# A change to a kernel

A Trainium2 kernel in raw Bass. Each change is traced through the code before it is run; then its result is given, and at the end why.

## The inputs

From the reference program:

~~~python
kernel_name = 'mk_decoder_postln_d2_seqx_r8_b80cb1'
~~~

The reference program's inputs, by name, type and shape:

~~~text
x: float32 [8, 128, 256]
ctx_2048: float32 [8, 128, 256]
L0_attn_qkv_w: float32 [768, 256]
L0_attn_qkv_b: float32 [768]
L0_attn_gate_w: float32 [256, 256]
L0_attn_gate_b: float32 [256]
L0_attn_proj_w: float32 [256, 256]
L0_attn_proj_b: float32 [256]
L0_attn_norm_w: float32 [256]
L0_xattn_ssm_kernel: float32 [16, 256]
L0_xattn_D: float32 [16]
L0_ffn_gate_weight: float32 [8, 256]
L0_ffn_gate_up_weights: float32 [8, 352, 256]
L0_ffn_down_weights: float32 [8, 256, 176]
L0_ffn_shared_gate_up: float32 [704, 256]
L0_ffn_shared_down: float32 [256, 352]
L1_attn_Wq: float32 [256, 2048]
L1_attn_bq: float32 [2048]
L1_attn_Wk: float32 [256, 128]
L1_attn_bk: float32 [128]
L1_attn_Wv: float32 [256, 128]
L1_attn_bv: float32 [128]
L1_attn_Wo: float32 [2048, 256]
L1_attn_bo: float32 [256]
L1_xattn_Wq: float32 [256, 256]
L1_xattn_Wk: float32 [256, 256]
L1_xattn_Wv: float32 [256, 256]
L1_ffn_Wr: float32 [256, 1]
L1_ffn_br: float32 [1]
L1_ffn_W1: float32 [256, 1024]
L1_ffn_b1: float32 [1024]
L1_ffn_W2: float32 [1024, 256]
L1_ffn_b2: float32 [256]
~~~

## The kernel

This version passes the check below. Parts that the changes do not touch are left out, as marked.

~~~python
from contextlib import ExitStack
import numpy as np
import concourse.bass as bass
from concourse import mybir
ALU = mybir.AluOpType
ACT = mybir.ActivationFunctionType
AX = mybir.AxisListType
F32 = mybir.dt.float32
BF16 = mybir.dt.bfloat16
U32 = mybir.dt.uint32
I32 = mybir.dt.int32
P = 128
B, T, C = 8, 128, 256
KC = C // P
PAIRS = B // 2
LN_EPS = 1e-5
RMS_EPS = 1e-6
QMAX = 127.0
TINY = 1e-5
ROUND = 12582912.0
H0, D0 = 16, 16
HS, DS = 16, 8
NE, FE = 8, 176
# ... lines 24 to 27 left out
H2, D2 = 32, 8
DFF = 1024
NFF = DFF // P
# ... lines 31 to 37 stand in the diff
for _name, _width in CONSTS.items():
    CONST_AT[_name] = (_at, _at + _width)
    _at += _width
NCONST = _at
def build(nc, a):
    ctx = ExitStack()
    with ctx:
        def sb(name, shape, dt=F32):
            return ctx.enter_context(nc.sbuf_tensor(name, shape, dt))
        def sem(name):
            return ctx.enter_context(nc.semaphore(name))
# ... lines 49 to 51 left out
        def bank(p, k):
            return PS[:, 4 * p + k, :]
        X = sb("X", [P, B, C])
        const = sb("const", [P, NCONST])
        ident_bf = sb("ident_bf", [P, P], BF16)
# ... lines 57 to 62 left out
        qkv_sign = signs[:, 0:KC * 3 * C // 2].bitcast(BF16).rearrange("p (k n) -> p k n", k=KC)
        proj_sign = signs[:, KC * 3 * C // 2:].bitcast(BF16).rearrange("p (k n) -> p k n", k=KC)
        CT = sb("CT", [P, 2, KC, P])
        proj_b = CT[:, 0, :, :].rearrange("p k t -> p (k t)")
        norm_w = CT[:, 1, :, :].rearrange("p k t -> p (k t)")
# ... lines 68 to 71 left out
        qkv_b = down[:, B * C:B * C + 3 * C]
        big = sb("big", [P, 2 * B * HS * DS * DS])
        Y = big[:, :].rearrange("p (l b n) -> p l b n", l=2, b=B)
# ... lines 75 to 92 left out
        Xc = sb("Xc", [P, 2, C])
        R = sb("R", [P, 2, C])
        XT = sb("XT", [P, 2, KC, P])
        WK = [sb(f"WK{i}", [P, 2, 2048]) for i in range(4)]
        xq = sb("xq", [P, 2, C], BF16)
        xqT = sb("xqT", [P, 2, KC, P], BF16)
        st = sb("st", [P, 2, 6])
# ... lines 100 to 105 stand in the diff
        rec = sb("rec", [P, 2, 64])
        msq = sb("msq", [P, 2, 64])
        rms = sb("rms", [P, 2, 64])
        wsc = sb("wsc", [P, 4])
        d_skip = sb("d_skip", [P, HS])
        lg = sb("lg", [P, 2, NE])
# ... lines 112 to 118 left out
        def cst(name, n=None):
            lo, hi = CONST_AT[name]
            return const[:, lo:hi if n is None else lo + n]
        ident = cst("ident")
        ones = cst("ones")
        const_in = sem("const_in")
        w0_in, w1_in, w2_in, w3_in, w4_in, w5_in = (sem(f"w{i}_in") for i in range(6))
        bf_made = sem("bf_made")
        pads_clear = sem("pads_clear")
        w_abs, w_abs_sum, w_scaled, w_signed = (sem(n) for n in ("w_abs", "w_abs_sum", "w_scaled", "w_signed"))
# ... lines 129 to 140 stand in the diff
            "E": "xT xT_sb qkv sq pad qkT qkT_sb s exp oT oT_sb o",
            "F": "rest logit diag row rank keep ew esum w pick gath gath_sb up gelu down ol pickT pickT_sb back resid stats rstd out",
        }
        S = {f"{stage}_{n}": sem(f"{stage}_{n}") for stage, text in names.items() for n in text.split()}
        def nth(j, p, per=1, k=1, before=0):
            return j * (2 * per) + (p * per + k + before)
        def staggered(eng, turn):
            turn((0, 0), None)
            turn((0, 1), (0, 0))
            with eng.Fori(1, PAIRS) as j:
# ... lines 151 to 156 stand in the diff
             "pick": w[:, 2048:3072].rearrange("p (b n) -> p b n", b=B),
             "pickT": w[:, 3072:4096].rearrange("p (b n) -> p b n", b=B)}
        w = WK[1][:, :, :].rearrange("p a b -> p (a b)")
        F["R"] = w[:, 0:2048].rearrange("p (b n) -> p b n", b=B)
# ... lines 161 to 169 left out
        HEADS_A_TURN = HS // PAIRS
# ... lines 171 to 173 left out
        def head(j, c, before=0):
# ... lines 175 to 180 left out
        def qk_products(eng, p, half):
            qkv = WK[0][:, p, 0:3 * C].rearrange("p (n h d) -> p n h d", n=3, h=H0)
            hs = slice(half * H0 // 2, (half + 1) * H0 // 2)
            return eng.tensor_tensor(WK[1 + half][:, p, :].rearrange("p (h g d) -> p h g d", h=H0 // 2, g=H0),
                                     qkv[:, 0, hs, :].unsqueeze(2).broadcast_to([P, H0 // 2, H0, D0]),
                                     qkv[:, 1, :, :].unsqueeze(1).broadcast_to([P, H0 // 2, H0, D0]), ALU.mult)
        def pv_products(eng, p, half):
            e = probs(p).rearrange("p (h g) -> p h g", h=H0)
            v = WK[0][:, p, 2 * C:3 * C].rearrange("p (g d) -> p d g", g=H0)
            hs = slice(half * H0 // 2, (half + 1) * H0 // 2)
# ... lines 191 to 196 stand in the diff
            return WK[2][:, p, i * 512:(i + 1) * 512]
        late2 = gu_w[:, :, :].rearrange("p k n -> p (k n)")
        def ET(p, i):
# ... lines 200 to 206 left out
        def _(sp):
            sp.dma_start(const[:, :], a["const"]).then_inc(const_in, 16)
            sp.dma_start(ctxT, a["ctxT"]).then_inc(const_in, 16)
            sp.dma_start(d_skip[:, :], rows("d_skip", HS)).then_inc(const_in, 16)
            for dst, src in ((qkv_w, a["qkv_w"]), (proj_w, a["proj_w"]),
                             (qkv_b, rows("qkv_b", 3 * C)), (proj_b, rows("proj_b", C)),
                             (norm_w, rows("norm_w", C))):
                sp.dma_start(dst, src).then_inc(w0_in, 16)
            for p in range(2):
                sp.sem_inc(x_free[p], 1)
            for s in range(5):
                if s == 1:
                    for dst, src in ((gu_w[:, :, :], a["gu_w"]), (w2, a["w2"])):
                        sp.dma_start(dst, src).then_inc(w2_in, 16)
                    sp.wait_ge(S["A_deq"], B)
                    sp.wait_ge(conv_kv, HS)
                    sp.dma_start(down_w, a["down_w"]).then_inc(w2_in, 16)
                if s == 2:
                    sp.wait_ge(S["B_g"], 2 * B)
                    for dst, src in ((wq, a["wq"]), (wkv, a["wkv"]), (wo, a["wo"]), (bq, rows("bq", H1 * D1)),
                                     (bkv, rows("bkv", 2 * D1)), (bo, rows("bo", C))):
                        sp.dma_start(dst, src).then_inc(w3_in, 16)
                    for dst, src in ((xwq, a["xwq"]), (xwkv, a["xwkv"])):
                        sp.dma_start(dst, src).then_inc(w4_in, 16)
                    for dst, src in ((wr, rows("wr", C)), (br, rows("br", 1)), (b1, a["b1"]),
                                     (w1, a["w1"]), (b2, rows("b2", C))):
                        sp.dma_start(dst, src).then_inc(w5_in, 16)
                with sp.Fori(PAIRS * s + 1, PAIRS * (s + 1) + 1) as n:
                    for p in range(2):
                        b = n * 2 + (p - 2 * PAIRS * s - 2)
                        if s:
                            sp.wait_ge(normed, n * 2 + (p - 2 * PAIRS * s - 2 + 1 + B * (s - 1) + 2))
                            src = X[:, b, :]
                        else:
# ... lines 241 to 248 stand in the diff
                        if s == 4:
                            sp.wait_ge(S["E_qkv"], n * 2 + (p - 2 * PAIRS * s - 2 + 1))
                            sp.dma_start(CT[:, p, :, :], a["ctxT"][:, b, :, :]).then_inc(ctx_in[p], 16)
            for b in range(B):
                sp.wait_ge(S["F_out"], b + 1)
                sp.dma_start(a["out"][b, :, :], X[:, b, :]).then_inc(S["F_rest"], 16)
# ... lines 255 to 261 stand in the diff
                pool.drain()
                pool.tensor_tensor(rstd[:, p, :], ve[:, p, :], cst("minus_half", 1), ALU.pow)
                pool.drain()
                pool.tensor_scalar(R[:, p, :], R[:, p, :], mv[:, p, 0:1], rstd[:, p, :], ALU.subtract, ALU.mult)
                pool.drain()
                pool.tensor_copy(X[:, j * 2 + p, :], R[:, p, :]).then_inc(normed, 1)
            pool.wait_ge(const_in, 48)
            def conv_heads(j, cs):
                for c in cs:
# ... lines 271 to 293 stand in the diff
                    pool.wait_ge(S["C_dl"], nth(*new))
                    pool.tensor_tensor(ex[:, p, :], cst("euler"), dl[:, p, :], ALU.pow).then_inc(S["C_ex"], 1)
                if old:
                    norm_tail(*old, 2)
            staggered(pool, turn)
            def rotate_half(j, p):
                q = WK[0][:, p, :].rearrange("p (h t d) -> p h t d", h=H1, t=2)
                o = WK[1][:, p, :].rearrange("p (h t d) -> p h t d", h=H1, t=2)
                sin = cst("sin").rearrange("p (t d) -> p t d", t=2)
                for i in range(4):
                    pool.wait_ge(S["D_qb"], nth(j, p, 4, i + 1))
                    hs = slice(4 * i, 4 * i + 4)
# ... lines 306 to 309 left out
            def divide(j, p):
                e = WK[1][:, p, :].rearrange("p (h k) -> p h k", h=H1)
                for i in range(4):
                    hs = slice(4 * i, 4 * i + 4)
# ... lines 314 to 316 left out
            def turn(new, old):
                if old:
                    divide(*old)
                if new:
                    rotate_half(*new)
                if old:
                    norm_tail(*old, 3)
# ... lines 324 to 328 left out
            pool.tensor_scalar(F["ve"], F["mv"][:, :, 1], LN_EPS, None, ALU.add)
            pool.drain()
            pool.tensor_tensor(F["rstd"], F["ve"], cst("minus_half", B), ALU.pow).then_inc(S["F_rstd"], 1)
        @block.vector
        def _(dve):
            def ln_stats(j, p, s):
                dve.drain()
                dve.bn_stats(st[:, p, :], R[:, p, :])
                dve.drain()
# ... lines 338 to 344 stand in the diff
                dve.drain()
                dve.reciprocal(sm[:, p, 3:4], sm[:, p, scale:scale + 1])
                dve.tensor_scalar(sm[:, p, scale + 1:scale + 2], sm[:, p, scale:scale + 1], wsc[:, wcol:wcol + 1],
                                  1.0 / QMAX, ALU.mult, ALU.mult)
# ... lines 349 to 355 stand in the diff
            dve.tensor_copy(causal_bf[:, :], cst("causal")).then_inc(bf_made, 1)
            dve.wait_ge(w0_in, 80)
            dve.tensor_reduce(wsc[:, 0:1], qkv_w, AX.XY, ALU.add, apply_absolute_value=True)
            dve.tensor_reduce(wsc[:, 1:2], proj_w, AX.XY, ALU.add, apply_absolute_value=True).then_inc(w_abs, 1)
            dve.wait_ge(w_abs_sum, 1)
            dve.tensor_scalar(wsc[:, 2:3], bank(1, 3)[:, 0:1], 1.0 / (3 * C * C), TINY, ALU.mult, ALU.max)
            dve.tensor_scalar(wsc[:, 3:4], bank(1, 3)[:, 1:2], 1.0 / (C * C), TINY, ALU.mult, ALU.max)
            dve.drain()
            def conv_taps(j, cs):
                for c in cs:
# ... lines 366 to 443 stand in the diff
                return bank(p, e % 4)[:, n - 2 * FE:n]
            def route(j, p):
                dve.wait_ge(S["C_gu"], nth(j, p, NU, 1))
# ... lines 447 to 450 left out
                dve.tensor_scalar(dl[:, p, :], lg[:, p, :], top[:, p, 0:1], None, ALU.subtract).then_inc(S["C_dl"], 1)
# ... lines 452 to 460 left out
                dve.tensor_copy(R[:, p, :], Xc[:, p, :]).then_inc(x_free[p], 1)
# ... lines 462 to 478 left out
            def residual(j, p):
                dve.wait_ge(S["C_y"], nth(j, p))
                dve.tensor_tensor(R[:, p, :], bank(p, 0)[:, 0:C], R[:, p, :], ALU.add)
                ln_stats(j, p, 2)
            def turn(new, old):
                if new:
                    route(*new)
                if old:
                    residual(*old)
                if new:
                    activate(*new)
            staggered(dve, turn)
            dve.wait_ge(w3_in, 96)
            def bias(j, p):
# ... lines 493 to 495 left out
                sin = cst("sin")
                dve.wait_ge(S["D_kv"], nth(j, p))
                dve.tensor_tensor(k, bank(p, 0)[:, 0:2 * D1], bkv, ALU.add).then_inc(S["D_kvb"], 1)
# ... lines 499 to 506 left out
                dve.tensor_tensor(R[:, p, :], Xc[:, p, :], bo, ALU.add).then_inc(x_free[p], 1)
                for i in range(4):
                    dve.wait_ge(S["D_q"], nth(j, p, 4, i + 1))
                    dve.tensor_tensor(q[:, i * 512:(i + 1) * 512], bank(p, (i + 1) % 4), bq[:, i * 512:(i + 1) * 512],
                                      ALU.add).then_inc(S["D_qb"], 1)
# ... lines 512 to 519 left out
            def row_max(j, p):
                for i in range(4):
                    hs = slice(4 * i, 4 * i + 4)
# ... lines 523 to 526 left out
            def one_over_sum(j, p):
                for i in range(4):
                    hs = slice(4 * i, 4 * i + 4)
# ... lines 530 to 539 left out
            def residual(j, p):
                dve.wait_ge(S["D_y"], nth(j, p))
                dve.tensor_tensor(R[:, p, :], bank(p, 1)[:, 0:C], R[:, p, :], ALU.add)
                ln_stats(j, p, 3)
            def turn(new, old):
# ... lines 545 to 591 left out
            def residual(j, p):
                dve.wait_ge(S["E_o"], nth(j, p))
                o = PS[:, 4 * p + 2:4 * p + 4, :].rearrange("p k (h d) -> p (k h) d", d=PAD)
                dve.reciprocal(rec[:, p, 0:H2], o[:, :, D2])
                dve.drain()
                att = WK[3][:, p, H2 * PAD:H2 * PAD + C]
                dve.tensor_tensor(att.rearrange("p (h d) -> p h d", d=D2), o[:, :, 0:D2],
                                  rec[:, p, 0:H2].unsqueeze(2).broadcast_to([P, H2, D2]), ALU.mult)
                dve.drain()
                dve.tensor_tensor(R[:, p, :], R[:, p, :], att, ALU.add)
                ln_stats(j, p, 4)
            def turn(new, old):
                if new:
                    normalise_qk(*new)
                if old:
                    residual(*old)
            staggered(dve, turn)
            dve.wait_ge(w5_in, 80)
            for b in range(B):
                dve.wait_ge(normed, 2 + 4 * B + b + 1)
# ... lines 612 to 630 left out
            dve.tensor_tensor(F["e"], F["logit"], F["max"], ALU.subtract).then_inc(S["F_rank"], 1)
# ... lines 632 to 642 left out
            dve.tensor_tensor(F["e"], F["e"], F["keep"], ALU.mult).then_inc(S["F_keep"], 1)
# ... lines 644 to 647 left out
            dve.tensor_scalar(F["R"], X[:, :, :], 2.0, None, ALU.mult)
# ... lines 649 to 652 left out
            dve.tensor_tensor(F["ol"], PS[:, 6, 0:C], b2, ALU.add).then_inc(S["F_ol"], 1)
            for b in range(B):
                dve.wait_ge(S["F_back"], b + 1)
                dve.scalar_tensor_tensor(F["R"][:, b, :], PS[:, b % 4, 0:C], F["w"][:, b:b + 1],
                                         F["R"][:, b, :], ALU.mult, ALU.add)
# ... lines 658 to 660 left out
                dve.bn_aggr(F["mv"][:, b, :], F["st"][:, b, :]).then_inc(S["F_stats"], 1)
            dve.wait_ge(S["F_rstd"], 1)
            for b in range(B):
                dve.tensor_scalar(X[:, b, :], F["R"][:, b, :], F["mv"][:, b, 0:1], F["rstd"][:, b:b + 1],
                                  ALU.subtract, ALU.mult).then_inc(S["F_out"], 1)
        @block.scalar
        def _(act):
# ... lines 668 to 673 stand in the diff
                        act.wait_ge(conv_half if l == 0 else conv_mm, head(j, c, before=2 * l))
                        copy(Y[:, l, :, :].rearrange("p b (h n) -> p b h n", h=HS)[:, :, j * HEADS_A_TURN + c, :],
                             bank(l, 3).rearrange("p (b n) -> p b n", b=B)).then_inc(conv_out, 1)
# ... lines 677 to 694 stand in the diff
            NU = NE + 1
            def silu(j, p, units):
# ... lines 697 to 710 left out
            def turn(new, old):
                if new:
                    xt_copy(*new, "C")
                if old:
                    copy_aT(*old)
                if new:
                    act.wait_ge(S["C_dl"], nth(*new))
                    silu(*new, range(NU))
            staggered(act, turn)
            def copy_kT(j, p):
                act.wait_ge(S["D_qkT"], nth(j, p, 5, 1))
                copy(WK[3][:, p, 512:512 + P], bank(p, 0)[:, 0:P]).then_inc(S["D_qkT_sb"], 1)
            def copy_qT(j, p):
                for i in range(4):
                    act.wait_ge(S["D_qkT"], nth(j, p, 5, i + 2))
                    copy(WK[2][:, p, i * 512:(i + 1) * 512], bank(p, (i + 1) % 4)).then_inc(S["D_qkT_sb"], 1)
# ... lines 727 to 735 left out
            def copy_pT(j, p):
                for i in range(2):
                    act.wait_ge(S["D_pT"], nth(j, p, 4, i + 1))
                    copy(PT3(p, i), bank(p, i + 1)).then_inc(S["D_pT_sa"], 1)
            def copy_o(j, p):
                for i in range(2):
                    act.wait_ge(S["D_o"], nth(j, p, 4, i + 1))
                    copy(WK[0][:, p, i * 512:(i + 1) * 512], bank(p, i + 1)).then_inc(S["D_o_sa"], 1)
            def turn(new, old):
                if new:
                    xt_copy(*new, "D")
                if old:
                    exponentials(*old)
                if old:
                    copy_pT(*old)
                if new:
                    copy_kT(*new)
                if old:
                    copy_o(*old)
                if new:
                    copy_qT(*new)
            staggered(act, turn)
            act.wait_ge(pads_clear, 1)
            def squares(j, p):
                act.wait_ge(S["E_qkv"], nth(j, p, before=2))
# ... lines 761 to 768 left out
            def exponentials(j, p, rd):
                for n in range(4 * rd, 4 * rd + 4):
                    act.wait_ge(S["E_s"], nth(j, p, 8, n + 1))
                    act.activation(WK[1 + n // 4][:, p, (n % 4) * 512:(n % 4 + 1) * 512], bank(p, n % 4), ACT.Exp,
                                   scale=D2 ** -0.5).then_inc(S["E_exp"], 1)
            def copy_oT(j, p):
                for i in range(2):
                    act.wait_ge(S["E_oT"], nth(j, p, 2, i + 1))
                    copy(OT(p)[:, i * 512:(i + 1) * 512], bank(p, i)).then_inc(S["E_oT_sb"], 1)
            def turn(new, old):
                if new:
                    xt_copy(*new, "E")
                if old:
                    exponentials(*old, 0)
                if new:
                    squares(*new)
                if old:
                    exponentials(*old, 1)
                if new:
                    copy_qkT(*new)
                if old:
                    copy_oT(*old)
# ... lines 791 to 798 left out
            for f in range(NFF):
                act.wait_ge(S["F_up"], f + 1)
                act.activation(F["hid"][:, f, :], PS[:, f % 4, 0:P], ACT.Gelu,
                               bias=b1[:, f:f + 1]).then_inc(S["F_gelu"], 1)
        @block.tensor
        def _(pe):
            def turn_x(j, p, s, stage):
                pe.wait_ge(x_in[p], j * 16 + (s * 64 + 16))
                for k in range(KC):
                    last = pe.transpose(bank(p, 0)[:, k * P:(k + 1) * P], Xc[:, p, k * P:(k + 1) * P], ident)
                last.then_inc(S[f"{stage}_xT"], 1)
            pe.sem_inc(conv_mm, 2)
            pe.sem_inc(S["E_qkv"], 2)
# ... lines 812 to 815 left out
            def conv_heads(j, cs):
                for c in cs:
                    near, far = toep[:, c % 2, 0:P], toep[:, c % 2, P:2 * P]
                    pe.wait_ge(conv_w, head(j, c))
                    pe.wait_ge(conv_kv, head(j, c))
                    pe.wait_ge(conv_out, j * (2 * HEADS_A_TURN) + (2 * c + 1))
                    pe.matmul(bank(0, 3), near, conv_kv_tile(c, 0), start=True, stop=True).then_inc(conv_half, 1)
                    pe.wait_ge(conv_out, j * (2 * HEADS_A_TURN) + (2 * c + 2))
# ... lines 824 to 872 stand in the diff
                for e in units:
                    lo = NE + e * 2 * FE if e else 0
                    hi = NE + (e + 1) * 2 * FE
# ... lines 876 to 903 left out
            def turn(new, old):
                if new:
                    pe.wait_ge(stats, nth(new[0] - 1, new[1], before=2 * B))
                    turn_x(*new, 2, "C")
                if old:
                    transpose_act(*old)
                if new:
                    pe.wait_ge(S["C_xT_sb"], nth(*new))
                    gates(*new, (0,))
                if old:
                    project_down(*old)
                if new:
                    gates(*new, range(1, NE))
                    shared_gates(*new)
# ... lines 918 to 924 left out
            def queries(j, p):
                pe.wait_ge(stats, nth(j - 1, p, before=3 * B))
# ... lines 927 to 933 left out
            def transpose_k(j, p):
                pe.wait_ge(S["D_qb"], nth(j, p, 4, 4))
                pe.transpose(bank(p, 0)[:, 0:P], WK[3][:, p, 0:D1], ident).then_inc(S["D_qkT"], 1)
# ... lines 937 to 966 left out
            def project(j, p):
                for i in range(4):
                    pe.wait_ge(S["D_o_sa" if i < 2 else "D_o_sv"], nth(j, p, 2, i % 2 + 1))
                    for h in range(4 * i, 4 * i + 4):
                        last = pe.matmul(bank(p, 1)[:, 0:C], WK[0][:, p, h * T:(h + 1) * T], wo[:, h, :],
                                         start=(h == 0), stop=(h == H1 - 1))
                last.then_inc(S["D_y"], 1)
            def turn(new, old):
# ... lines 975 to 1035 left out
            def turn(new, old):
# ... lines 1037 to 1087 left out
def constants():
    c = np.zeros((P, NCONST), np.float32)
    def put(name, value):
        c[:, CONST_AT[name][0]:CONST_AT[name][1]] = value
# ... lines 1092 to 1096 left out
    put("causal", np.where(t[None, :] <= t[:, None], 0.0, -1e30))
    inv_freq = (1.0 / np.float32(10000.0) ** (np.arange(0, D1, 2, dtype=np.float32) / np.float32(D1))).astype(np.float32)
    ang = (t.astype(np.float32)[:, None] * inv_freq[None, :]).astype(np.float32)
    put("cos", np.tile(np.cos(ang), (1, 2)))
    put("sin", np.concatenate([-np.sin(ang), np.sin(ang)], axis=1))
# ... lines 1102 to 1107 stand in the diff
def kernel(**inputs):
    import concourse.bacc as _bacc
    from concourse.bass_utils import run_bass_kernel_spmd as _run
# ... lines 1111 to 1152 left out
~~~

## The check

Each version is built for the chip and then run in the instruction-level simulator with its race detector on. The run must end, and the outputs must be finite and agree with the reference within bounds. A version can fail by a data race, a semaphore race, a deadlock, NaN or inf, wrong values, a read of memory that it has not written, or a refusal by the build. The simulator fills memory that was never written with NaN and refuses most reads of bytes that still belong to an earlier tile. The race detector takes semaphore waits and drains, with what follows from them, as order. Queue order serves between TensorE's matmuls and transposes, except in the row-tile case below; on another engine it does not order a compute instruction's write after an earlier compute instruction's read, whatever the distance. It also counts as data races, when nothing orders them, two engines on one PSUM bank and 32-partition quadrant, reads included; two matmuls from different row tiles of one tiling mode into one bank and quadrant; and two Pool instructions in which different Q7 cores both read or both write the same 16 partitions, the cores being counted from each operand's start partition. A wait on an engine's compute instruction covers its earlier compute instructions. Most reads of SBUF or PSUM bytes last written under another tensor's name are refused, padding included.

## Change 1, to the kernel above

~~~diff
--- before.py
+++ after.py
@@ -31,7 +31,7 @@
 TOPK = 16
 PAD = 32
 CONSTS = {"ident": 128, "ones": 128, "before": 128, "iota": 128, "causal": 128, "cos": 128,
-          "sin": 128, "minus_half": 64, "rms_eps": 64, "ln_eps": 1,
+          "sin": 128, "minus_half": 64, "rms_eps": 64, "ln_eps": 1, "minus_one": 1,
           "euler": 8, "first_slot": 8}
 CONST_AT = {}
 _at = 0
@@ -100,6 +100,8 @@
         mv = sb("mv", [P, 2, 2])
         ve = sb("ve", [P, 2, 1])
         rstd = sb("rstd", [P, 2, 1])
+        nmean = sb("nmean", [P, 2, 1])
+        shift = sb("shift", [P, 2, 1])
         sm = sb("sm", [P, 2, 16])
         mx = sb("mx", [P, 2, 16])
         nmx = sb("nmx", [P, 2, 16])
@@ -129,12 +131,13 @@
         x_in = [sem(f"x_in{p}") for p in range(2)]
         x_free = [sem(f"x_free{p}") for p in range(2)]
         stats = sem("stats")
+        ln_scale = sem("ln_scale")
         normed = sem("normed")
         ctx_in = [sem(f"ctx_in{p}") for p in range(2)]
         toep_in = [sem(f"toep_in{p}") for p in range(2)]
         conv_w, conv_kv, conv_half, conv_mm, conv_out = (sem(n) for n in ("conv_w", "conv_kv", "conv_half", "conv_mm", "conv_out"))
         names = {
-            "A": "xq xqT xqT_sb qkv deq qk_hi sub exp pv_lo pv_hi att ss rms xq2 xq2T xq2T_sb y",
+            "A": "xq xqT xqT_sb qkv deq qk_hi sub exp pv_lo pv_hi qk att ss rms xq2 xq2T xq2T_sb y",
             "B": "xT g o",
             "C": "xT xT_sb dl ex cw gu silu act aT aT_sb y",
             "D": "xT xT_sb kv kvb q qb rot half qkT qkT_sb s max exp rsum pn pT pT_sa pT_sv o o_sa o_sv y",
@@ -151,6 +154,14 @@
                 turn((j, 0), (j - 1, 1))
                 turn((j, 1), (j, 0))
             turn(None, (PAIRS - 1, 1))
+        def staggered3(eng, turn):
+            turn((0, 0), None, None)
+            turn((0, 1), (0, 0), None)
+            with eng.Fori(1, PAIRS) as j:
+                turn((j, 0), (j - 1, 1), (j - 1, 0))
+                turn((j, 1), (j, 0), (j - 1, 1))
+            turn(None, (PAIRS - 1, 1), (PAIRS - 1, 0))
+            turn(None, None, (PAIRS - 1, 1))
         w = WK[0][:, :, :].rearrange("p a b -> p (a b)")
         F = {"diag": w[:, 0:1024].rearrange("p (b n) -> p b n", b=B),
              "tmp": w[:, 1024:2048].rearrange("p (b n) -> p b n", b=B),
@@ -191,6 +202,8 @@
             return eng.tensor_tensor(WK[1 + half][:, p, :].rearrange("p (h d g) -> p h d g", h=H0 // 2, d=D0),
                                      e[:, hs, :].unsqueeze(2).broadcast_to([P, H0 // 2, D0, H0]),
                                      v.unsqueeze(1).broadcast_to([P, H0 // 2, D0, H0]), ALU.mult)
+        def att_q(p):
+            return WK[3][:, p, 768:768 + C // 2].bitcast(BF16)
         def probs(p):
             return WK[3][:, p, 0:H0 * H0]
         def PT3(p, i):
@@ -241,8 +254,8 @@
                             src = a["x"][b, :, :]
                         sp.wait_ge(x_free[p], n)
                         sp.dma_start(Xc[:, p, :], src).then_inc(x_in[p], 16)
-                        if s == 0 and p == 1:
-                            for c in range(HEADS_A_TURN):
+                        if s == 0:
+                            for c in (2 * p, 2 * p + 1):
                                 h = n * HEADS_A_TURN + (c - HEADS_A_TURN)
                                 sp.wait_ge(conv_mm, n * HEADS_A_TURN + (c + 1 - HEADS_A_TURN))
                                 sp.dma_start(toep[:, c % 2, :], a["toep"][h, :, :]).then_inc(toep_in[c % 2], 16)
@@ -255,7 +268,6 @@
             sp.wait_ge(S["F_rest"], 16 * B)
         @block.gpsimd
         def _(pool):
-            pool.sem_inc(normed, 2)
             def norm_tail(j, p, s):
                 pool.wait_ge(stats, nth(j, p, before=B * s))
                 pool.tensor_tensor(ve[:, p, :], mv[:, p, 1:2], cst("ln_eps"), ALU.add)
@@ -271,23 +283,36 @@
                     pool.wait_ge(conv_mm, head(j, c))
                     conv_products(pool, j, c, 0)
                     conv_products(pool, j, c, 1).then_inc(conv_kv, 1)
-            with pool.Fori(0, PAIRS) as j:
-                conv_heads(j, (0, 1))
-                for p in range(2):
+            def ln_factors(j, p, s):
+                pool.wait_ge(stats, nth(j, p, before=B * s))
+                pool.tensor_tensor(ve[:, p, :], mv[:, p, 1:2], cst("ln_eps"), ALU.add)
+                pool.tensor_tensor(nmean[:, p, :], mv[:, p, 0:1], cst("minus_one"), ALU.mult)
+                pool.drain()
+                pool.tensor_tensor(rstd[:, p, :], ve[:, p, :], cst("minus_half", 1), ALU.pow)
+                pool.drain()
+                pool.tensor_tensor(shift[:, p, :], nmean[:, p, :], rstd[:, p, :], ALU.mult).then_inc(ln_scale, 1)
+            def turn(new, old, older):
+                if old:
+                    j, p = old
+                    pool.wait_ge(S["A_exp"], nth(j, p))
+                    pv_products(pool, p, 1).then_inc(S["A_pv_hi"], 1)
+                if older:
+                    ln_factors(*older, 0)
+                if new:
+                    j, p = new
                     pool.wait_ge(S["A_deq"], nth(j, p))
                     qk_products(pool, p, 1).then_inc(S["A_qk_hi"], 1)
-                conv_heads(j, (2, 3))
-                for p in range(2):
-                    pool.wait_ge(S["A_exp"], nth(j, p))
-                    pv_products(pool, p, 1).then_inc(S["A_pv_hi"], 1)
-                for p in range(2):
+                    conv_heads(j, (2 * p, 2 * p + 1))
+                if old:
+                    j, p = old
                     pool.wait_ge(S["A_ss"], nth(j, p))
                     pool.tensor_tensor(rms[:, p, 0:1], sm[:, p, 4:5], cst("minus_half", 1), ALU.pow).then_inc(S["A_rms"], 1)
-                for p in range(2):
-                    norm_tail(j, p, 0)
-            with pool.Fori(0, PAIRS) as j:
-                for p in range(2):
-                    norm_tail(j, p, 1)
+            staggered3(pool, turn)
+            def turn(new, old):
+                if old:
+                    ln_factors(*old, 1)
+            staggered(pool, turn)
+            pool.wait_ge(normed, 2 + 2 * B)
             def turn(new, old):
                 if new:
                     p = new[1]
@@ -338,7 +363,7 @@
                 dve.bn_aggr(mv[:, p, :], st[:, p, :]).then_inc(stats, 1)
             def r_free(j, p, s):
                 dve.wait_ge(normed, nth(j, p, before=B * s))
-            def quantise(j, p, src, scale, wcol):
+            def quantise(j, p, src, dst, scale, wcol):
                 dve.tensor_reduce(sm[:, p, scale:scale + 1], src, AX.X, ALU.max, apply_absolute_value=True)
                 dve.drain()
                 dve.tensor_scalar(sm[:, p, scale:scale + 1], sm[:, p, scale:scale + 1], TINY, None, ALU.max)
@@ -349,7 +374,7 @@
                 dve.drain()
                 dve.tensor_scalar(XN_q[:, p, :], src, sm[:, p, 3:4], QMAX, ALU.mult, ALU.mult)
                 dve.drain()
-                return dve.tensor_scalar(xq[:, p, :], XN_q[:, p, :], ROUND, -ROUND, ALU.add, ALU.add)
+                return dve.tensor_scalar(dst, XN_q[:, p, :], ROUND, -ROUND, ALU.add, ALU.add)
             XN_q = WK[3][:, :, 1024:1280]
             dve.wait_ge(const_in, 48)
             dve.tensor_copy(ident_bf[:, :], ident)
@@ -366,78 +391,100 @@
                     dve.wait_ge(toep_in[c % 2], j * 32 + (16 * (c // 2) + 16))
                     dve.scalar_tensor_tensor(toep[:, c % 2, 0:P], ident, d_skip[:, bass.ds(j * HEADS_A_TURN + c, 1)],
                                              toep[:, c % 2, 0:P], ALU.mult, ALU.add).then_inc(conv_w, 1)
-            with dve.Fori(0, PAIRS) as j:
-                for p in range(2):
-                    dve.wait_ge(x_in[p], j * 16 + 16)
-                    quantise(j, p, Xc[:, p, :], 0, 2).then_inc(S["A_xq"], 1)
-                for p in range(2):
-                    dve.wait_ge(S["A_qkv"], nth(j, p))
-                    dve.scalar_tensor_tensor(WK[0][:, p, 0:2 * C], bank(p, 1), sm[:, p, 1:2], qkv_b[:, 0:2 * C],
-                                             ALU.mult, ALU.add)
-                    dve.scalar_tensor_tensor(WK[0][:, p, 2 * C:3 * C], bank(p, 2)[:, 0:C], sm[:, p, 1:2],
-                                             qkv_b[:, 2 * C:3 * C], ALU.mult, ALU.add).then_inc(S["A_deq"], 1)
-                conv_taps(j, (0, 1))
-                dve.drain()
-                for p in range(2):
-                    e = probs(p)
-                    qk_products(dve, p, 0)
-                    dve.drain()
-                    for half in range(2):
-                        if half:
-                            dve.wait_ge(S["A_qk_hi"], nth(j, p))
-                        dve.tensor_reduce(e[:, half * 128:half * 128 + 128],
-                                          WK[1 + half][:, p, :].rearrange("p (n d) -> p n d", d=D0), AX.X, ALU.add)
-                    dve.drain()
-                    dve.tensor_reduce(mx[:, p, :], e.rearrange("p (h g) -> p h g", h=H0), AX.X, ALU.max)
-                    dve.drain()
-                    dve.tensor_tensor(e.rearrange("p (h g) -> p h g", h=H0), e.rearrange("p (h g) -> p h g", h=H0),
-                                      mx[:, p, :].unsqueeze(2).broadcast_to([P, H0, H0]), ALU.subtract)\
-                        .then_inc(S["A_sub"], 1)
-                conv_taps(j, (2, 3))
-                for p in range(2):
-                    dve.wait_ge(S["A_exp"], nth(j, p))
-                    pv_products(dve, p, 0).then_inc(S["A_pv_lo"], 1)
-                    dve.tensor_reduce(nmx[:, p, :], probs(p).rearrange("p (h g) -> p h g", h=H0), AX.X, ALU.add)
-                    dve.drain()
-                    dve.reciprocal(rec[:, p, 0:H0], nmx[:, p, :])
-                    dve.drain()
-                for p in range(2):
-                    att = WK[3][:, p, 512:512 + C]
-                    dve.wait_ge(S["A_att"], nth(j, p))
-                    dve.tensor_tensor(att.rearrange("p (h d) -> p h d", d=D0),
-                                      bank(p, 1)[:, 0:C].rearrange("p (h d) -> p h d", d=D0),
-                                      rec[:, p, 0:H0].unsqueeze(2).broadcast_to([P, H0, D0]), ALU.mult)
-                    dve.drain()
-                    dve.tensor_tensor_reduce(XN_q[:, p, :], att, att, 1.0 / C, RMS_EPS, ALU.mult, ALU.add, sm[:, p, 4:5])\
-                        .then_inc(S["A_ss"], 1)
-                for p in range(2):
-                    att = WK[3][:, p, 512:512 + C]
-                    dve.wait_ge(S["A_rms"], nth(j, p))
-                    dve.scalar_tensor_tensor(att, att, rms[:, p, 0:1], norm_w, ALU.mult, ALU.mult)
-                    dve.drain()
-                    quantise(j, p, att, 5, 3).then_inc(S["A_xq2"], 1)
-                for p in range(2):
-                    dve.wait_ge(S["A_y"], nth(j, p))
-                    r_free(j, p, 0)
-                    dve.scalar_tensor_tensor(R[:, p, :], bank(p, 2)[:, 0:C], sm[:, p, 6:7], proj_b, ALU.mult, ALU.add)
-                    dve.drain()
-                    dve.tensor_tensor(R[:, p, :], R[:, p, :], Xc[:, p, :], ALU.add).then_inc(x_free[p], 1)
-                    ln_stats(j, p, 0)
+            def quantise_x(j, p):
+                dve.wait_ge(x_in[p], j * 16 + 16)
+                quantise(j, p, Xc[:, p, :], xq[:, p, :], 0, 2).then_inc(S["A_xq"], 1)
+            def dequantise(j, p):
+                dve.wait_ge(S["A_qkv"], nth(j, p))
+                dve.scalar_tensor_tensor(WK[0][:, p, 0:2 * C], bank(p, 1), sm[:, p, 1:2], qkv_b[:, 0:2 * C],
+                                         ALU.mult, ALU.add)
+                dve.scalar_tensor_tensor(WK[0][:, p, 2 * C:3 * C], bank(p, 2)[:, 0:C], sm[:, p, 1:2],
+                                         qkv_b[:, 2 * C:3 * C], ALU.mult, ALU.add).then_inc(S["A_deq"], 1)
+                dve.drain()
+            def qk_sums(j, p):
+                e = probs(p).rearrange("p (h g) -> p h g", h=H0)
+                qk_products(dve, p, 0)
+                dve.drain()
+                dve.tensor_reduce(probs(p)[:, 0:P], WK[1][:, p, :].rearrange("p (n d) -> p n d", d=D0), AX.X, ALU.add)
+                dve.drain()
+                dve.wait_ge(S["A_qk"], nth(j, p))
+                score = (e[:, 0:H0 // 2, :], bank(p, 2)[:, C:C + P].rearrange("p (h g) -> p h g", g=H0))
+                for half in (1, 0):
+                    dve.tensor_reduce(mx[:, p, half * H0 // 2:(half + 1) * H0 // 2], score[half], AX.X, ALU.max)
+                dve.drain()
+                for half in range(2):
+                    hs = slice(half * H0 // 2, (half + 1) * H0 // 2)
+                    last = dve.tensor_tensor(e[:, hs, :], score[half], mx[:, p, hs].unsqueeze(2).broadcast_to([P, H0 // 2, H0]),
+                                             ALU.subtract)
+                last.then_inc(S["A_sub"], 1)
+            def start_residual(j, p, bias):
+                r_free(j, p, 0)
+                dve.tensor_tensor(R[:, p, :], Xc[:, p, :], bias, ALU.add).then_inc(x_free[p], 1)
+            def weighted_v(j, p):
+                dve.wait_ge(S["A_exp"], nth(j, p))
+                pv_products(dve, p, 0).then_inc(S["A_pv_lo"], 1)
+                dve.tensor_reduce(nmx[:, p, :], probs(p).rearrange("p (h g) -> p h g", h=H0), AX.X, ALU.add)
+                dve.drain()
+                dve.reciprocal(rec[:, p, 0:H0], nmx[:, p, :])
+                dve.drain()
+            def attended(j, p):
+                att = WK[3][:, p, 512:512 + C]
+                dve.wait_ge(S["A_att"], nth(j, p))
+                dve.tensor_tensor(att.rearrange("p (h d) -> p h d", d=D0),
+                                  bank(p, 1)[:, 0:C].rearrange("p (h d) -> p h d", d=D0),
+                                  rec[:, p, 0:H0].unsqueeze(2).broadcast_to([P, H0, D0]), ALU.mult)
+                dve.drain()
+                dve.tensor_tensor_reduce(XN_q[:, p, :], att, att, 1.0 / C, RMS_EPS, ALU.mult, ALU.add, sm[:, p, 4:5])\
+                    .then_inc(S["A_ss"], 1)
+            def quantise_att(j, p):
+                att = WK[3][:, p, 512:512 + C]
+                dve.wait_ge(S["A_rms"], nth(j, p))
+                dve.scalar_tensor_tensor(att, att, rms[:, p, 0:1], norm_w, ALU.mult, ALU.mult)
+                dve.drain()
+                quantise(j, p, att, att_q(p), 5, 3).then_inc(S["A_xq2"], 1)
+            def residual(j, p):
+                dve.wait_ge(S["A_y"], nth(j, p))
+                dve.scalar_tensor_tensor(R[:, p, :], bank(p, 2)[:, 0:C], sm[:, p, 6:7], R[:, p, :], ALU.mult, ALU.add)
+                ln_stats(j, p, 0)
+            def turn(new, old, older):
+                if new:
+                    quantise_x(*new)
+                if older:
+                    residual(*older)
+                if old:
+                    weighted_v(*old)
+                if new:
+                    dequantise(*new)
+                    conv_taps(new[0], (2 * new[1], 2 * new[1] + 1))
+                    qk_sums(*new)
+                if old:
+                    attended(*old)
+                if new:
+                    start_residual(*new, proj_b)
+                if old:
+                    quantise_att(*old)
+            staggered3(dve, turn)
             dve.wait_ge(conv_out, 2 + 2 * HS)
-            with dve.Fori(0, PAIRS) as j:
-                for p in range(2):
-                    dve.wait_ge(S["B_xT"], nth(j, p))
-                    for l in range(2):
-                        dve.tensor_tensor(WK[0][:, p, l * 1024:(l + 1) * 1024].rearrange("p (i h j) -> p h i j", i=DS, j=DS),
-                                          Y[:, l, j * 2 + p, :].rearrange("p (h i j) -> p h i j", i=DS, j=DS),
-                                          bank(p, 0)[:, l * P:(l + 1) * P].rearrange("p (h i) -> p h i", i=DS)
-                                          .unsqueeze(3).broadcast_to([P, HS, DS, DS]), ALU.mult)\
-                            .then_inc(S["B_g"], 1)
-                for p in range(2):
-                    dve.wait_ge(S["B_o"], nth(j, p))
-                    r_free(j, p, 1)
-                    dve.tensor_tensor(R[:, p, :], bank(p, 1)[:, 0:C], Xc[:, p, :], ALU.add).then_inc(x_free[p], 1)
-                    ln_stats(j, p, 1)
+            def gate(j, p):
+                dve.wait_ge(S["B_xT"], nth(j, p))
+                for l in range(2):
+                    dve.tensor_tensor(WK[0][:, p, l * 1024:(l + 1) * 1024].rearrange("p (i h j) -> p h i j", i=DS, j=DS),
+                                      Y[:, l, j * 2 + p, :].rearrange("p (h i j) -> p h i j", i=DS, j=DS),
+                                      bank(p, 0)[:, l * P:(l + 1) * P].rearrange("p (h i) -> p h i", i=DS)
+                                      .unsqueeze(3).broadcast_to([P, HS, DS, DS]), ALU.mult)\
+                        .then_inc(S["B_g"], 1)
+                r_free(j, p, 1)
+                dve.tensor_copy(R[:, p, :], Xc[:, p, :]).then_inc(x_free[p], 1)
+            def residual(j, p):
+                dve.wait_ge(S["B_o"], nth(j, p))
+                dve.tensor_tensor(R[:, p, :], bank(p, 1)[:, 0:C], R[:, p, :], ALU.add)
+                ln_stats(j, p, 1)
+            def turn(new, old):
+                if new:
+                    gate(*new)
+                if old:
+                    residual(*old)
+            staggered(dve, turn)
             NU = NE + 1
             def unit(p, e):
                 n = NE + 2 * FE if e == 0 else 2 * FE
@@ -668,6 +715,11 @@
             def copy(dst, src):
                 return act.activation(dst, src, ACT.Copy)
             act.sem_inc(conv_out, 2)
+            act.sem_inc(normed, 2)
+            def normalise(j, p, s):
+                act.wait_ge(ln_scale, nth(j, p, before=B * s))
+                act.activation(X[:, j * 2 + p, :], R[:, p, :], ACT.Identity, bias=shift[:, p, :], scale=rstd[:, p, :])\
+                    .then_inc(normed, 1)
             def conv_copies(j, cs):
                 for c in cs:
                     for l in range(2):
@@ -677,18 +729,28 @@
             act.wait_ge(w0_in, 80)
             act.activation(qkv_sign, qkv_w, ACT.Sign)
             act.activation(proj_sign, proj_w, ACT.Sign).then_inc(w_signed, 1)
-            with act.Fori(0, PAIRS) as j:
-                for p in range(2):
-                    act.wait_ge(S["A_xqT"], nth(j, p))
-                    copy(xqT[:, p, :, :].rearrange("p k t -> p (k t)"), bank(p, 0)[:, 0:P].bitcast(BF16)).then_inc(S["A_xqT_sb"], 1)
-                conv_copies(j, (0, 1))
-                for p in range(2):
-                    act.wait_ge(S["A_sub"], nth(j, p))
+            def copy_xqT(j, p, made, copied):
+                act.wait_ge(made, nth(j, p))
+                copy(xqT[:, p, :, :].rearrange("p k t -> p (k t)"),
+                     bank(p, 0 if made is S["A_xqT"] else 1)[:, 0:P].bitcast(BF16)).then_inc(copied, 1)
+            def turn(new, old, older):
+                if new:
+                    copy_xqT(*new, S["A_xqT"], S["A_xqT_sb"])
+                if older:
+                    normalise(*older, 0)
+                if new:
+                    j, p = new
+                    conv_copies(j, (2 * p,))
+                    act.wait_ge(S["A_sub"], nth(*new))
                     act.activation(probs(p), probs(p), ACT.Exp, scale=D0 ** -0.5).then_inc(S["A_exp"], 1)
-                conv_copies(j, (2, 3))
-                for p in range(2):
-                    act.wait_ge(S["A_xq2T"], nth(j, p))
-                    copy(xqT[:, p, :, :].rearrange("p k t -> p (k t)"), bank(p, 1)[:, 0:P].bitcast(BF16)).then_inc(S["A_xq2T_sb"], 1)
+                    conv_copies(j, (2 * p + 1,))
+                if old:
+                    copy_xqT(*old, S["A_xq2T"], S["A_xq2T_sb"])
+            staggered3(act, turn)
+            def turn(new, old):
+                if old:
+                    normalise(*old, 1)
+            staggered(act, turn)
             def xt_copy(j, p, stage):
                 act.wait_ge(S[f"{stage}_xT"], nth(j, p))
                 copy(XT[:, p, :, :].rearrange("p k t -> p (k t)"), bank(p, 0)[:, 0:C]).then_inc(S[f"{stage}_xT_sb"], 1)
@@ -824,49 +886,68 @@
                     pe.matmul(bank(1, 3), near, conv_kv_tile(c, 1), start=True, stop=False)
                     pe.matmul(bank(1, 3), far, conv_kv_tile(c, 0), start=False, stop=True).then_inc(conv_mm, 1)
             pe.wait_ge(w_signed, 1)
-            with pe.Fori(0, PAIRS) as j:
-                for p in range(2):
-                    pe.wait_ge(S["A_xq"], nth(j, p))
+            def transpose_xq(j, p, xq_p, k0, made, done):
+                pe.wait_ge(made, nth(j, p))
+                for k in range(KC):
+                    last = pe.transpose(bank(p, k0)[:, 0:P].bitcast(BF16)[:, k * P:(k + 1) * P], xq_p[:, k * P:(k + 1) * P], ident_bf[:, :])
+                last.then_inc(done, 1)
+            def qkv(j, p):
+                pe.wait_ge(S["A_xqT_sb"], nth(j, p))
+                for n, (lo, hi) in enumerate(((0, 512), (512, 768))):
                     for k in range(KC):
-                        last = pe.transpose(bank(p, 0)[:, 0:P].bitcast(BF16)[:, k * P:(k + 1) * P], xq[:, p, k * P:(k + 1) * P], ident_bf[:, :])
-                    last.then_inc(S["A_xqT"], 1)
-                for p in range(2):
-                    pe.wait_ge(S["A_xqT_sb"], nth(j, p))
-                    for n, (lo, hi) in enumerate(((0, 512), (512, 768))):
-                        for k in range(KC):
-                            last = pe.matmul(bank(p, 1 + n)[:, 0:hi - lo], xqT[:, p, k, :], qkv_sign[:, k, lo:hi],
-                                             start=(k == 0), stop=(k == KC - 1))
-                    last.then_inc(S["A_qkv"], 1)
-                conv_heads(j, range(HEADS_A_TURN))
-                for p in range(2):
-                    for half, made in enumerate((S["A_pv_lo"], S["A_pv_hi"])):
-                        pe.wait_ge(made, nth(j, p))
-                        for g in range(H0):
-                            last = pe.matmul(bank(p, 1)[:, half * P:(half + 1) * P], ident,
-                                             WK[1 + half][:, p, :].rearrange("p (n g) -> p g n", g=H0)[:, g, :],
-                                             start=(g == 0), stop=(g == H0 - 1))
-                    last.then_inc(S["A_att"], 1)
-                for p in range(2):
-                    pe.wait_ge(S["A_xq2"], nth(j, p))
-                    for k in range(KC):
-                        last = pe.transpose(bank(p, 1)[:, 0:P].bitcast(BF16)[:, k * P:(k + 1) * P], xq[:, p, k * P:(k + 1) * P], ident_bf[:, :])
-                    last.then_inc(S["A_xq2T"], 1)
-                for p in range(2):
-                    pe.wait_ge(S["A_xq2T_sb"], nth(j, p))
-                    for k in range(KC):
-                        last = pe.matmul(bank(p, 2)[:, 0:C], xqT[:, p, k, :], proj_sign[:, k, :], start=(k == 0), stop=(k == KC - 1))
-                    last.then_inc(S["A_y"], 1)
-            with pe.Fori(0, PAIRS) as j:
-                for p in range(2):
-                    turn_x(j, p, 1, "B")
-                for p in range(2):
-                    for l in range(2):
-                        pe.wait_ge(S["B_g"], nth(j, p, 2, l + 1))
-                        for i in range(DS):
-                            c = l * 1024 + i * P
-                            last = pe.matmul(bank(p, 1)[:, l * P:(l + 1) * P], WK[0][:, p, c:c + P], ident,
-                                             start=(i == 0), stop=(i == DS - 1))
-                    last.then_inc(S["B_o"], 1)
+                        last = pe.matmul(bank(p, 1 + n)[:, 0:hi - lo], xqT[:, p, k, :], qkv_sign[:, k, lo:hi],
+                                         start=(k == 0), stop=(k == KC - 1))
+                last.then_inc(S["A_qkv"], 1)
+            def pv_sums(j, p):
+                for half, made in enumerate((S["A_pv_lo"], S["A_pv_hi"])):
+                    pe.wait_ge(made, nth(j, p))
+                    for g in range(H0):
+                        last = pe.matmul(bank(p, 1)[:, half * P:(half + 1) * P], ident,
+                                         WK[1 + half][:, p, :].rearrange("p (n g) -> p g n", g=H0)[:, g, :],
+                                         start=(g == 0), stop=(g == H0 - 1))
+                last.then_inc(S["A_att"], 1)
+            def qk_sums(j, p):
+                pe.wait_ge(S["A_qk_hi"], nth(j, p))
+                for d in range(D0):
+                    last = pe.matmul(bank(p, 2)[:, C:C + P], ident,
+                                     WK[2][:, p, :].rearrange("p (n d) -> p d n", d=D0)[:, d, :],
+                                     start=(d == 0), stop=(d == D0 - 1))
+                last.then_inc(S["A_qk"], 1)
+            def project(j, p):
+                pe.wait_ge(S["A_xq2T_sb"], nth(j, p))
+                for k in range(KC):
+                    last = pe.matmul(bank(p, 2)[:, 0:C], xqT[:, p, k, :], proj_sign[:, k, :], start=(k == 0), stop=(k == KC - 1))
+                last.then_inc(S["A_y"], 1)
+            def turn(new, old, older):
+                if new:
+                    transpose_xq(*new, xq[:, new[1], :], 0, S["A_xq"], S["A_xqT"])
+                if older:
+                    pe.wait_ge(stats, nth(*older))
+                if new:
+                    qkv(*new)
+                if old:
+                    pv_sums(*old)
+                if new:
+                    qk_sums(*new)
+                    conv_heads(new[0], (2 * new[1], 2 * new[1] + 1))
+                if old:
+                    transpose_xq(*old, att_q(old[1]), 1, S["A_xq2"], S["A_xq2T"])
+                    project(*old)
+            staggered3(pe, turn)
+            def gated_sums(j, p):
+                for l in range(2):
+                    pe.wait_ge(S["B_g"], nth(j, p, 2, l + 1))
+                    for i in range(DS):
+                        c = l * 1024 + i * P
+                        last = pe.matmul(bank(p, 1)[:, l * P:(l + 1) * P], WK[0][:, p, c:c + P], ident,
+                                         start=(i == 0), stop=(i == DS - 1))
+                last.then_inc(S["B_o"], 1)
+            def turn(new, old):
+                if new:
+                    turn_x(*new, 1, "B")
+                if old:
+                    gated_sums(*old)
+            staggered(pe, turn)
             NU = NE + 1
             pe.wait_ge(w2_in, 48)
             def gates(j, p, units):
@@ -1102,6 +1183,7 @@
     put("minus_half", -0.5)
     put("rms_eps", RMS_EPS)
     put("ln_eps", LN_EPS)
+    put("minus_one", -1.0)
     put("euler", np.e)
     put("first_slot", TOPK * np.arange(B)[None, :])
     return c
~~~

### Trace

1. The hunks, in order:
 - CONSTS gains "minus_one" (1 column), which constants() fills with -1.0. New SBUF tiles are nmean and shift, both [P,2,1]. New semaphores are ln_scale and A_qk.
 - staggered3 is a three-deep software pipeline. att_q is a bf16 view of WK[3][:,p,768:896].
 - SP: toep loads become two per (n,p) instead of four at p==1.
 - Pool: sem_inc(normed,2) leaves; ln_factors replaces norm_tail for stages 0 and 1; wait normed >= 18 before stage C.
 - DVE: stages A and B become pipelined functions. quantise takes a dst. Half of the scores are read from bank(p,2)[256:384].
 - ACT: sem_inc(normed,2) and normalise, which writes X and increments normed. copy_xqT runs in turns.
 - PE: stage A in turns, with qk_sums into bank(p,2)[256:384]; stage B in turns.

2. Schedule. With i = 2j+p, staggered3 gives (0,-,-), (1,0,-), (2,1,0) ... (7,6,5), (-,7,6), (-,-,7). Every item is new, old and older once. nth(j,p) = i+1, so the counts match.

3. toep. For n=1, p=0, c=0 SP waits conv_mm >= 1, which the initial 2 meets. For item i, slot c%2 has received 16(i+1), and DVE waits 32j+16(c//2)+16 with c//2 = p, the same number. The reload for head h needs h-1 finished heads, that is heads up to h-2, the last user of the slot. Closed.

4. Can stage A deadlock? In turn i:
 - DVE quantise_x needs x_in. SP reached that load after waiting for heads of turn i-2.
 - PE transposes, waits stats(i-2), which DVE residual(i-2) gives from A_y of PE's turn i-1, then runs qkv.
 - Pool needs A_exp(i-1), from ACT's previous turn, and stats(i-2).
 - ACT copies head 2p before waiting for A_sub. Among ACT's copies, PE's second head waits only for those of the first, and PE's qk_sums precedes conv_heads, so A_sub can arrive.
 - Pool's A_ss(i-1) follows its conv_heads, and DVE attended needs only pv_sums.
 No cycle appears.

5. PSUM banks in A.
 - bank(p,2): qkv(i) follows "pe.wait_ge(stats, nth(*older))", so residual(i-2) has read it. qk_sums waits A_qk_hi, which Pool raises after A_deq, so dequantise has finished. project waits A_xq2T_sb, after the DVE score reads.
 - bank(p,1): qkv(i) follows project(i-2), which waited for ACT's xq2T copy. pv_sums(i) follows A_pv_lo, after dequantise.
 - bank(p,0): the previous xqT copy was awaited by qkv(i-2).
 The score tensor_tensor has one PSUM input. The Trainium skill's PSUM page allows VectorE one, so it is legal.

6. SBUF in A.
 - WK[2][p]: PE reads the qk products before A_qk; Pool's pv products overwrite after A_exp, which follows A_sub and A_qk. Pool's next qk products wait A_deq(i), after DVE's wait on A_att(i-2).
 - WK[1][p] and WK[0][p] are rewritten by DVE after A_att(i-2).
 - xqT[p]: ACT waits A_xqT(i), after PE project(i-2). xq and att_q are separate, and A_qkv and A_y cover their readers.
 - probs, mx, rec, nmx and sm have drains between dependent uses; dequantise ends in dve.drain().
 Other occupants of WK[3] columns 768:896 would be in left-out lines; no printed line of stage A touches them.

7. LayerNorm handoff. normalise computes R*rstd + (-mean*rstd) with Identity; bias and scale are [P,1] pointers, legal on ScalarE. start_residual(i) waits normed >= i+1, initial 2, so normalise(i-2) is complete. residual(i) then rewrites mv, and Pool reaches rstd and shift only after stats(i), past that same wait. Closed.

8. Can two producers of normed meet one wait? ACT gives 2+16 = 18; Pool's norm_tail increments start only after "pool.wait_ge(normed, 2 + 2 * B)", that is 18. Closed.

9. Stage B across engines. gate(i) overwrites WK[0][p] after residual(i-2) waited B_o. turn_x(i) writes bank(p,0) after gated_sums(i-2) waited both B_g. gated_sums(i) writes bank(p,1) after B_g(i), issued after residual(i-2). SP overwrites Xc[p] after x_free, whose copy follows B_xT, so PE's read is covered. Closed.

10. Stage B on DVE alone: what orders R? gate ends with "dve.tensor_copy(R[:, p, :], Xc[:, p, :]).then_inc(x_free[p], 1)"; residual starts with "dve.wait_ge(S["B_o"], nth(j, p))" and then reads and writes R[:, p, :] in place. The drain of ln_stats comes only after that add.
 First trips on the queue: turn 0 is gate(0): two products, r_free >= 9, copy to R[0]. Turn 1 is gate(1): wait B_xT >= 2, two products, r_free >= 10, copy to R[1]; then residual(0): wait B_o >= 1, add on R[0]. No drain lies between the copy to R[0] and the add.

11. Does a semaphore chain supply the order?
 - B_o(0) comes from gated_sums(0), which waits B_g >= 1 and >= 2. Those increments sit on gate(0)'s products, before the copy, so they do not cover it.
 - B_xT(1) comes from turn_x(0,1), which waits x_in[1]; SP issued that load after x_free[1] >= 5, given by stage A.
 - normed >= 10 is ACT's normalise of stage A item 7.
 - The copy's own x_free[0] feeds SP's load of item 2, on which nothing before residual(0) waits.
 So nothing orders write and read. The Trainium skill states on its VectorE page that the pipeline flush does not make a same-engine read-after-write safe; it also measured that one intervening op hides the stale read, so values may come out right on this path. The check's detector, however, takes waits and drains as order.

12. Middle trip: turn 2 is gate(2), residual(1). The copy to R[1] lies in turn 1 before residual(0), whose ln_stats drains, so R[1] is ordered. The same holds through item 7. Only item 0 is exposed. In stage A start_residual(0) and residual(0) are two turns apart, with turn 1's drains between, so the same split is safe there.

13. Weighing. Handshakes, banks and counts close. The one open pair is DVE's tensor_copy into R[:,0,:] in gate(0) and the tensor_tensor on R[:,0,:] in residual(0), with no drain or wait between them on any schedule. The forecast is a data race reported at the start of stage B. The remaining doubt is whether the detector accepts queue order for a same-engine write followed by a read at this distance.

Verdict before the run: it fails with a data race (chance of passing: 27 in 100).

### Result

The version failed with a data race.

~~~text
RaceCondition: Single-core race (core 0)
READ(R) without proper synchronization with prior op WRITE(R) which is DVE instruction #273, but this READ is only synchronized with DVE instructions through #272.
Prior Instruction I-1112 : DVE TensorCopy wait:S[normed]>=9 out=[dt.float32@R_set:[[512, 128], [1, 256]]] in=[dt.float32@Xc_set:[[512, 128], [1, 256]]]  update:S[x_free0]++1
Current Instruction I-1119 : DVE TensorTensor wait:S[B_o]>=1 out=[dt.float32@R_set:[[512, 128], [1, 256]]] in=[dt.float32@PS_set+512:[[4096, 128], [1, 256]], dt.float32@R_set:[[512, 128], [1, 256]]] op=AluOpType.add 
~~~

## Trying a fix

Step 10 found this fault. I-1112, DVE instruction #273, is the copy to R[:, 0, :] in gate(0); I-1119 is the add in residual(0), waiting B_o >= 1 and ordered only through #272. The read needs a drain, placed in residual after that wait.

~~~diff
--- before.py
+++ after.py
@@ -478,4 +478,5 @@
             def residual(j, p):
                 dve.wait_ge(S["B_o"], nth(j, p))
+                dve.drain()
                 dve.tensor_tensor(R[:, p, :], bank(p, 1)[:, 0:C], R[:, p, :], ALU.add)
                 ln_stats(j, p, 1)
~~~

The drain completes every earlier DVE instruction before the add, so gate(0)'s copy into R[:, 0, :] is ordered, and the same holds for each later item. It adds no semaphore count, no space and no wait on another engine, so the deadlock argument is unchanged. The run stopped at the start of stage B, so the doubt left is a second fault hidden there or at the handover to stage C, for example in tiles that later loads reuse. Chance of passing: 86 in 100.

The patched version passed the check.

The run confirms that a drain before the add closes the reported race and that no second fault shows in the simulator; the patched version was not run on a chip. The patch cures the fault and keeps both pipelines. It drains at that point in all eight items, though by step 12 only item 0 lacked order. A drain after the copy in `gate` would also supply the order.

## Why change 1 failed

The check's rule decides the case: on DVE a read after a write needs a drain or a covering wait, and queue order does not serve. The VectorE page agrees that the pipeline flush alone does not make such a read safe. That page also measured that one intervening DVE op removes the stale read, so harm on a chip is unclear.

Before the change a single DVE add per item wrote R in stage B, and the drain that opens `ln_stats` preceded its first read.

The trace in hindsight. Steps 10 and 11 decided it, and step 12 rightly confines the exposure to item 0. The words "no drain or wait between them" in step 13 hold only for a wait that covers the copy: the waits on `B_xT`, `normed` and `B_o` lie between the two instructions, and by step 11 none of them covers it.

Step 6 left other occupants of WK[3] columns 768:896 to left-out lines.

The result settles the open doubt of step 13: the detector does not accept queue order for this DVE write followed by a read. The trace named no second fault, and the run of the patched version showed none.

To carry over. When an instruction on an engine other than TensorE is split into a write in one pipeline turn and a read or in-place update in a later turn, look for a drain or a covering wait between them on the first trips too, and check which instruction carries the increment that the wait rests on.
